# A change to a kernel

A Trainium2 kernel in raw Bass. Each change is traced through the code before it is run; then its result is given, and at the end why.

## The inputs

From the reference program:

~~~python
kernel_name = 'mk_gnn_preln_d1_gnn_r64_b75b6d'
_drawn_inputs = setup_inputs
def setup_inputs(seed: int=0):
    np.random.seed(seed)
    _w = jnp.asarray
    def _rec_inputs():
        import jax
        import jax.numpy as jnp
        _gk = jax.random.key(seed)
        x = -0.000202 + 1 * jax.random.normal(jax.random.fold_in(_gk, 1), (100000, 128), jnp.float32)
        src = jax.random.randint(jax.random.fold_in(_gk, 2), (50000,), 0, 100000, jnp.int32)
        dst = jax.random.randint(jax.random.fold_in(_gk, 3), (50000,), 0, 100000, jnp.int32)
        _o = jnp.argsort(dst, stable=True)
        src = src[_o]
        dst = dst[_o]
        edge_type_4 = jax.random.randint(jax.random.fold_in(_gk, 12), (50000,), 0, 4, jnp.int32)
        return (x, src, dst, edge_type_4)
    x, src, dst, edge_type_4 = _rec_inputs()
    def _L0_gnn_setup():
        import jax, jax.numpy as jnp
        import numpy as np
        N_NODES = 50000
        N_EDGES = 10000
        HIDDEN = 128
        EDGE_TYPES = 4
        key = jax.random.key(seed)
        ks = jax.random.split(key, 12)
        H, T = (HIDDEN, EDGE_TYPES)
        s1 = 1.0 / np.sqrt(2 * H)
        s2 = 1.0 / np.sqrt(H)
        return {'x': jax.random.normal(ks[0], (N_NODES, H), dtype=jnp.float32), 'edge_index': jax.random.randint(ks[1], (2, N_EDGES), 0, N_NODES, dtype=jnp.int64), 'edge_type': jax.random.randint(ks[2], (N_EDGES,), 0, T, dtype=jnp.int64), 'W1': jax.random.uniform(ks[3], (T, 2 * H, H), jnp.float32, -s1, s1), 'b1': jax.random.uniform(ks[4], (T, H), jnp.float32, -s1, s1), 'W2': jax.random.uniform(ks[5], (T, H, H), jnp.float32, -s2, s2), 'b2': jax.random.uniform(ks[6], (T, H), jnp.float32, -s2, s2), 'W_ih': jax.random.uniform(ks[7], (3 * H, H), jnp.float32, -s2, s2), 'W_hh': jax.random.uniform(ks[8], (3 * H, H), jnp.float32, -s2, s2), 'b_ih': jax.random.uniform(ks[9], (3 * H,), jnp.float32, -s2, s2), 'b_hh': jax.random.uniform(ks[10], (3 * H,), jnp.float32, -s2, s2)}
    _L0_gnn_all = _L0_gnn_setup()
    _L0_gnn_in = {k: v for k, v in _L0_gnn_all.items() if k in ('W1', 'b1', 'W2', 'b2', 'W_ih', 'W_hh', 'b_ih', 'b_hh')}
    del _L0_gnn_all
    return {'x': x, 'src': src, 'dst': dst, 'edge_type_4': edge_type_4, 'L0_gnn_W1': _L0_gnn_in['W1'], 'L0_gnn_b1': _L0_gnn_in['b1'], 'L0_gnn_W2': _L0_gnn_in['W2'], 'L0_gnn_b2': _L0_gnn_in['b2'], 'L0_gnn_W_ih': _L0_gnn_in['W_ih'], 'L0_gnn_W_hh': _L0_gnn_in['W_hh'], 'L0_gnn_b_ih': _L0_gnn_in['b_ih'], 'L0_gnn_b_hh': _L0_gnn_in['b_hh']}
def setup_inputs(seed=0):
    import zlib
    import numpy as np
    out = dict(_drawn_inputs(seed))
    spreads = {}
    factors = {'L0_gnn_b1': 27.024, 'L0_gnn_b2': 6.062, 'L0_gnn_b_hh': 4.909, 'L0_gnn_b_ih': 2.683}
    for name, (base, spread) in spreads.items():
        noise = np.random.default_rng([zlib.crc32(name.encode()), seed]).standard_normal(out[name].shape)
        drawn = base * np.exp(spread * noise) if base else spread * noise
        out[name] = jnp.asarray(drawn.astype(out[name].dtype))
    for name, factor in factors.items():
        out[name] = (out[name] * factor).astype(out[name].dtype)
    return out
~~~

## The kernel

This version passes the check below. Parts that the changes do not touch are left out, as marked.

~~~python
from contextlib import ExitStack
import concourse.bass as bass
from concourse import mybir
F32 = mybir.dt.float32
F32R = mybir.dt.float32r
BF16 = mybir.dt.bfloat16
I32 = mybir.dt.int32
ALU = mybir.AluOpType
ACT = mybir.ActivationFunctionType
AX_X = mybir.AxisListType.X
P = 128
D = 128
TYPES = 4
TILES = 4
GROUP = TILES * P
EPS = 1e-5
BIG = float(2 ** 100)
UNROLL = 4
HEAD = 8
BUCKETS = 32
HIST_PARTS = 4
PITCH = 144
ROW = D + 1
def groups_of(rows):
    return -(-rows // GROUP)
def due(value):
    return not isinstance(value, int) or value > 0
def within(g, count):
    return not isinstance(g, int) or 0 <= g < count
def uses(g, slot, ring, inc):
    return (g - slot) * (inc // ring) + inc
def pipeline(eng, count, first, last, step):
    end = (count - UNROLL) // UNROLL * UNROLL
    for i in range(first, HEAD):
        step(i, i % UNROLL)
    with eng.Fori(HEAD, end - UNROLL + 1, UNROLL) as i:
        for j in range(UNROLL):
            step(i + j, j)
    for i in range(end, count + last):
        step(i, i % UNROLL)
def gnn_layer(nc, x, edge_rows, dst_cols, dst_flat, types, W1, b1, W2, b2, WihT, WhhT, b_ih, b_hh, out):
    NODES = x.shape[0]
    NG = groups_of(NODES)
    EG = edge_rows.shape[1]
    ECOLS = EG * TILES
    EROWS = ECOLS * P
    DENSE = EROWS + 1
    messages = nc.dram_tensor("messages", (DENSE + NG * GROUP, PITCH), F32, kind="Internal").ap()
    starts_dram = nc.dram_tensor("starts", (BUCKETS * BUCKETS,), I32, kind="Internal").ap()
    ctx = ExitStack()
    with ctx:
        def sb(name, shape, dt=F32):
            return ctx.enter_context(nc.sbuf_tensor(name, shape, dt))
        def sem(name):
            return ctx.enter_context(nc.semaphore(name))
        iota_i = sb("iota_i", [P, P], I32)
        iota = sb("iota", [P, P])
        part_i = sb("part_i", [P, 3], I32)
        part = sb("part", [P, 3])
        ident = sb("ident", [P, P])
        tile_base_i = sb("tile_base_i", [P, NG * TILES], I32)
        tile_base = sb("tile_base", [P, NG * TILES])
        power = sb("power", [P, 2 * TILES])
        gathers_may_start = sb("gathers_may_start", [1, 1])
        ones128 = sb("ones128", [P, P])
        ones32 = ones128[:, 0:BUCKETS]
# ... lines 67 to 90 left out
        minus_big = sb("minus_big", [2 * TYPES, TYPES])
        dst_i = sb("dst_i", [P, ECOLS], I32)
        dst_f = sb("dst_f", [P, ECOLS])
        q_i = sb("q_i", [P, 2, ECOLS], I32)
        q_f = sb("q_f", [P, 2, ECOLS])
        block_mask = sb("block_mask", [P, 4])
        hist4 = sb("hist4", [P, 4, BUCKETS])
# ... lines 98 to 108 left out
        general = sb("general", [1, 1], I32)
        g_row = sb("g_row", [P, 1], I32)
# ... lines 111 to 134 left out
        shift = sb("shift", [P, 2, 2 * TILES])
        n_all = sb("n_all", [P, ECOLS * BUCKETS])
        taken = [0]
        def carve(ring, width):
            at = taken[0]
            taken[0] += ring * width
            return n_all[:, at:at + ring * width].rearrange("p (r w) -> p r w", r=ring)
# ... lines 142 to 151 left out
        n_out = carve(4, GROUP)
        n_win = sb("n_win", [P, 4, TILES, ROW])
        n_rel = sb("n_rel", [P, 2, TILES])
        n_h_hi = e_r_hi[:, 0, 0:2, :]
        n_h_lo = e_r_lo[:, 0, 0:2, :]
        n_a_hi = e_r_hi[:, 1, 0:2, :]
        n_a_lo = e_r_lo[:, 1, 0:2, :]
        half = ECOLS * BUCKETS // 2
        high_1h = n_all[:, 0:half].bitcast(BF16).rearrange("p (c b) -> p c b", b=BUCKETS)
        low_1h = n_all[:, half:2 * half].bitcast(BF16).rearrange("p (c b) -> p c b", b=BUCKETS)
        descend = n_all[:, 0:2 * ECOLS].bitcast(I32).rearrange("p (a c) -> p a c", a=2)
        descends = n_all[:, 2 * ECOLS:3 * ECOLS]
        g_all = n_out.rearrange("p r w -> p (r w)")
        g_blank = g_all[:, 0:TILES * PITCH].rearrange("p (k d) -> p k d", k=TILES)
        g_all = g_all[:, TILES * PITCH:]
        g_sum, g_dst, g_same, g_msg = (g_all[:, at:at + PITCH] for at in range(0, 4 * PITCH, PITCH))
        bank = [ctx.enter_context(nc.psum_tensor(f"bank{b}", [P, GROUP], F32)) for b in range(8)]
        s_weights = sem("s_weights")
# ... lines 170 to 178 left out
        s_hist = sem("s_hist")
        s_hist_ops = sem("s_hist_ops")
        s_start_mm = sem("s_start_mm")
        s_starts_i = sem("s_starts_i")
        s_starts_out = sem("s_starts_out")
        s_starts = sem("s_starts")
        s_descend = sem("s_descend")
        s_tiles_seen = sem("s_tiles_seen")
        s_odd_ops = sem("s_odd_ops")
        s_odd = sem("s_odd")
        s_odd_mm = sem("s_odd_mm")
        s_general = sem("s_general")
        g_zeroed = sem("g_zeroed")
        g_blanked = sem("g_blanked")
        g_cleared = sem("g_cleared")
        g_loaded = sem("g_loaded")
        g_spread = sem("g_spread")
        g_across = sem("g_across")
        g_samed = sem("g_samed")
        g_added = sem("g_added")
        g_indexed = sem("g_indexed")
        g_may = sem("g_may")
        g_fetched = sem("g_fetched")
        g_summed = sem("g_summed")
        g_scattered = sem("g_scattered")
        g_starts = sem("g_starts")
        e_staged = sem("e_staged")
        e_gated = sem("e_gated")
        e_gathered = [sem(f"e_gathered{s}") for s in range(2)]
        e_typed = [sem(f"e_typed{s}") for s in range(4)]
        e_stored = [sem(f"e_stored{s}") for s in range(4)]
        ln_ops = sem("ln_ops")
        e_var = sem("e_var")
        e_std = sem("e_std")
        e_recip = sem("e_recip")
        e_shift = sem("e_shift")
        e_normed = sem("e_normed")
        e_turned = sem("e_turned")
        e_hhi = sem("e_hhi")
        e_hlo = sem("e_hlo")
        e_oh = sem("e_oh")
# ... lines 220 to 253 left out
        N_WEIGHTS = 10
        N_SPLITS = 5
        LN_STEPS = 3
        block = ctx.enter_context(nc.Block())
        @block.sync
        def _(sp):
# ... lines 260 to 272 left out
            def edge_io(i, m):
                g, s = i + 2, (m + 2) % 4
                if within(g, EG):
                    if due(g - 3):
                        sp.wait_ge(e_oh, g - 3)
                    sp.dma_start(e_type[:, s, :], types[:, bass.ds(g * GROUP, GROUP)]
                                 .to_broadcast([2 * TYPES, GROUP])).then_inc(e_typed[s], 16)
                g, s = i - 3, (m - 3) % 4
                if within(g, EG):
                    sp.wait_ge(e_msged, g + 1)
                    sp.wait_ge(e_dsted, g + 1)
                    sp.dma_start(messages[bass.ds(g * GROUP, GROUP), 0:ROW].rearrange("(k p) d -> p k d", p=P),
                                 e_msg[:, s]).then_inc(e_stored[s], 16)
                if isinstance(i, int) and i == 5:
                    sp.wait_ge(s_hist, 1)
                    for n in range(2):
                        sp.dma_start(descend[:, n, :], dst_flat[n:n + EROWS].rearrange("(p c) -> p c", p=P)
                                     ).then_inc(s_descend, 16)
                if isinstance(i, int) and i == 7:
                    sp.wait_ge(s_starts_i, 1)
                    sp.dma_start(starts_dram.rearrange("(h l) -> h l", l=BUCKETS), starts_i[:]
                                 ).then_inc(s_starts_out, 16)
                    sp.wait_ge(s_starts_out, 16)
                    sp.dma_start(starts[:], starts_dram.rearrange("(a n) -> a n", a=1)).then_inc(s_starts, 16)
            pipeline(sp, EG, -2, 3, edge_io)
            for s in range(4):
                sp.wait_ge(e_stored[s], uses((EG - 1 - s) // 4 * 4 + s, s, 4, 16))
            sp.wait_ge(s_starts, 16)
            sp.wait_ge(s_general, 1)
            with sp.If(sp.value_load(general[:], min_val=0, max_val=1) > 0):
                with sp.Fori(0, NG) as g:
                    sp.wait_ge(g_blanked, g + 1)
                    sp.dma_start(messages[bass.ds(g * GROUP + DENSE, GROUP), :].rearrange("(k p) d -> p k d", p=P),
                                 g_blank).then_inc(g_cleared, 16)
                sp.dma_start(messages[DENSE - 1:DENSE, :], g_blank[0:1, 0, :]).then_inc(g_cleared, 16)
                with sp.Fori(0, ECOLS) as c:
                    sp.wait_ge(g_summed, c)
                    sp.dma_start(g_msg[:, 0:ROW], messages[bass.ds(c * P, P), 0:ROW]).then_inc(g_loaded, 16)
                sp.wait_ge(g_scattered, 16 * ECOLS)
                sp.wait_ge(g_starts, 1)
            TAIL = NODES - (NG - 1) * GROUP
            parts = [(k, min(P, TAIL - k * P)) for k in range(TILES) if TAIL > k * P]
            def node_io(i, m):
                g, s = i + 3, (m + 3) % 4
                if within(g, NG):
                    if due(g - 3):
                        sp.wait_ge(n_xhed, g - 3)
                    if isinstance(g, int) and g == NG - 1:
                        for k, rows in parts:
                            sp.dma_start(n_x[0:rows, s, k * D:(k + 1) * D],
                                         x[g * GROUP + k * P:g * GROUP + k * P + rows, :]).then_inc(n_loaded[s], 16)
                    else:
                        sp.dma_start(n_x[:, s, :].rearrange("p (k d) -> p k d", k=TILES),
                                     x[bass.ds(g * GROUP, GROUP), :].rearrange("(k p) d -> p k d", p=P)
                                     ).then_inc(n_loaded[s], 16)
                    if due(g - 3):
                        sp.wait_ge(n_summed, g - 3)
                    for k in range(TILES):
                        start = sp.value_load(starts[0:1, bass.ds(g * TILES + k, 1)],
                                              min_val=0, max_val=DENSE + NG * GROUP - P)
                        sp.dma_start(n_win[:, s, k, :], messages[bass.ds(start, P), 0:ROW]
                                     ).then_inc(n_windowed[s], 16)
                g, s = i - 2, (m - 2) % 4
                if within(g, NG):
                    sp.wait_ge(n_outed, g + 1)
                    if isinstance(g, int) and g == NG - 1:
                        for k, rows in parts:
                            sp.dma_start(out[g * GROUP + k * P:g * GROUP + k * P + rows, :],
                                         n_out[0:rows, s, k * D:(k + 1) * D]).then_inc(n_stored[s], 16)
                    else:
                        sp.dma_start(out[bass.ds(g * GROUP, GROUP), :].rearrange("(k p) d -> p k d", p=P),
                                     n_out[:, s, :].rearrange("p (k d) -> p k d", k=TILES)
                                     ).then_inc(n_stored[s], 16)
            pipeline(sp, NG, -3, 2, node_io)
            for s in range(4):
                last = (NG - 1 - s) // 4 * 4 + s
                extra = 16 * (len(parts) - 1) if last == NG - 1 else 0
                sp.wait_ge(n_stored[s], uses(last, s, 4, 16) + extra)
        @block.gpsimd
        def _(pool):
            nc.gpsimd.iota(iota_i[:], pattern=[[1, P]], base=0, channel_multiplier=0)
            nc.gpsimd.iota(tile_base_i[:], pattern=[[P, NG * TILES]], base=0, channel_multiplier=0)
            nc.gpsimd.iota(part_i[:, 0:1], pattern=[[0, 1]], base=0, channel_multiplier=1).then_inc(s_iota, 1)
            nc.gpsimd.memset(power[:], -0.5).then_inc(s_power, 1)
            pool.wait_ge(s_power, 1)
            def stage(g, s):
                nc.gpsimd.tensor_copy(rows_now[:, s, :], rows_all[:, bass.ds(g, 1), :]
                                      .rearrange("p a k -> p (a k)")).then_inc(e_staged, 1)
            pool.wait_ge(s_rows, 16)
            stage(0, 0)
            def gather(g, m):
                if within(g + 1, EG):
                    stage(g + 1, (m + 1) % 4)
                pool.wait_ge(e_staged, g + 1)
                if due(g):
                    pool.wait_ge(e_gated, g)
                if due(g - 1):
                    pool.wait_ge(e_normed, g - 1)
                nc.gpsimd.tensor_tensor(gathers_may_start[:], power[0:1, 0:1], power[0:1, 0:1],
                                        ALU.add).then_inc(e_gated, 1)
                for k in range(2 * TILES):
                    nc.gpsimd.indirect_dma_start(
                        e_x[:, m % 2, k, :], None, x,
                        bass.IndirectOffsetOnAxis(ap=rows_now[:, m % 4, k:k + 1], axis=0)
                    ).then_inc(e_gathered[m % 2], 16)
            pipeline(pool, EG, 0, 0, gather)
            def node_side(i, m):
                g, s = i - 1, (m - 1) % 2
                if within(g, NG):
                    pool.wait_ge(n_ded, g + 1)
                    pool.wait_ge(n_zed, g + 1)
                    if due(g - 1):
                        pool.wait_ge(n_back, g - 1)
                    nc.gpsimd.tensor_tensor(n_e[:, s, :], n_d[:, s, :], n_zc[:, s, :], ALU.mult).then_inc(n_eed, 1)
                g, s = i + 2, (m + 2) % 4
                if within(g, NG):
                    pool.wait_ge(n_var, g + 1)
                    if due(g - 1):
                        pool.wait_ge(n_normed, g - 1)
                    nc.gpsimd.tensor_tensor(rstd[:, s % 2, 0:TILES], var[:, s % 2, 0:TILES], power[:, 0:TILES],
                                            ALU.pow).then_inc(n_rstd, 1)
                    pool.wait_ge(n_rstd, g + 1)
                    nc.gpsimd.tensor_tensor(shift[:, s % 2, 0:TILES], minus_mean[:, s % 2, 0:TILES],
                                            rstd[:, s % 2, 0:TILES], ALU.mult).then_inc(n_shift, 1)
                g, s = i + 3, (m + 3) % 4
                if within(g, NG):
                    pool.wait_ge(n_windowed[s], uses(g, s, 4, 64))
                    if due(g - 1):
                        pool.wait_ge(n_seled, g - 1)
                    nc.gpsimd.tensor_tensor(
                        n_rel[:, s % 2, :], n_win[:, s, :, D:ROW].rearrange("p k a -> p (k a)"),
                        tile_base[:, bass.ds(g * TILES, TILES)], ALU.subtract).then_inc(n_reled, 1)
                g, s = i + 1, (m + 1) % 4
                if within(g, NG):
                    pool.wait_ge(n_normed, g + 1)
                    if due(g - 3):
                        pool.wait_ge(n_outed, g - 3)
                    nc.gpsimd.tensor_tensor(n_xh[:, s, :], n_h[:, s % 2, :], n_x[:, s, :], ALU.add).then_inc(n_xhed, 1)
            pool.wait_ge(s_general, 1)
            with pool.If(pool.value_load(general[:], min_val=0, max_val=1) > 0):
                pool.wait_ge(g_cleared, 16 * (NG + 1))
                with pool.Fori(0, ECOLS) as c:
                    pool.wait_ge(g_indexed, c + 1)
                    pool.wait_ge(g_scattered, 16 * c)
                    nc.gpsimd.tensor_tensor(gathers_may_start[:], power[0:1, 0:1], power[0:1, 0:1],
                                            ALU.add).then_inc(g_may, 1)
                    nc.gpsimd.indirect_dma_start(g_sum, None, messages,
                                                 bass.IndirectOffsetOnAxis(ap=g_row[:], axis=0)).then_inc(g_fetched, 16)
                    pool.wait_ge(g_summed, c + 1)
                    pool.wait_ge(g_may, 2 * c + 1)
                    nc.gpsimd.tensor_tensor(gathers_may_start[:], power[0:1, 0:1], power[0:1, 0:1],
                                            ALU.add).then_inc(g_may, 1)
                    nc.gpsimd.indirect_dma_start(messages, bass.IndirectOffsetOnAxis(ap=g_row[:], axis=0), g_sum,
                                                 None).then_inc(g_scattered, 16)
            pipeline(pool, NG, -3, 1, node_side)
        @block.vector
        def _(dve):
            chain = [0]
            def link(ins):
                chain[0] += 1
                ins.then_inc(s_prep, 1)
                dve.wait_ge(s_prep, chain[0])
            V = nc.vector
            dve.wait_ge(s_iota, 1)
            V.tensor_copy(iota[:], iota_i[:])
            V.tensor_copy(tile_base[:], tile_base_i[:])
            V.tensor_scalar(part_i[:, 1:2], part_i[:, 0:1], 5, None, ALU.arith_shift_right)
            V.memset(ones128[:], 1.0)
            V.tensor_scalar(r4_i[:], part_i[0:2 * TYPES, 0:1], TYPES - 1, None, ALU.bitwise_and)
            link(V.tensor_scalar(part_i[:, 2:3], part_i[:, 0:1], BUCKETS - 1, None, ALU.bitwise_and))
            V.tensor_copy(r4[:], r4_i[:])
            link(V.tensor_copy(part[:], part_i[:]))
            V.tensor_scalar(block_mask[:], iota[:, 0:4], part[:, 1:2], None, ALU.is_equal)
            V.tensor_scalar(same_high[:], iota[:, 0:BUCKETS], part[:, 2:3], None, ALU.is_equal)
            V.tensor_scalar(later_high[:], iota[:, 0:BUCKETS], part[:, 2:3], None, ALU.is_gt)
            V.tensor_scalar(pick[:], iota[0:2 * TYPES, 0:TYPES], r4[:], None, ALU.is_equal)
            V.tensor_scalar(upper[:, 0:1], part[0:2 * TYPES, 0:1], float(TYPES), None, ALU.is_lt)
            V.tensor_scalar(upper[:, 1:2], part[0:2 * TYPES, 0:1], float(TYPES), None, ALU.is_ge)
            link(V.tensor_scalar(ident[:], iota[:], part[:, 0:1], None, ALU.is_equal))
            link(V.tensor_scalar(minus_big[:], pick[:], BIG, -BIG, ALU.mult, ALU.add))
            link(V.tensor_scalar(minus_big[:], minus_big[:], upper[:, 0:1], None, ALU.mult))
            dve.wait_ge(s_weights, 16 * N_WEIGHTS)
            dve.wait_ge(s_split_hi, N_SPLITS)
# ... lines 456 to 459 left out
            link(V.tensor_tensor(bias_lo[:], bias[:], bias_hi[:].bitcast(F32), ALU.subtract))
            link(V.tensor_scalar(bias_parts[:], bias_hi[:].bitcast(F32), upper[:, 0:1], None, ALU.mult))
            link(V.scalar_tensor_tensor(out=bias_parts[:], in0=bias_lo[:].bitcast(F32), scalar=upper[:, 1:2],
                                        in1=bias_parts[:], op0=ALU.mult, op1=ALU.add))
            V.tensor_copy(bias2[:], bias_parts[:, 1, :])
            for t in range(TYPES):
                V.tensor_scalar(bias1[:, t, :], bias_parts[:, 0, :], pick[:, t:t + 1], minus_big[:, t:t + 1],
                                ALU.mult, ALU.add)
            link(V.tensor_tensor(bsum[:], bih[:], bhh[:], ALU.add))
            V.tensor_scalar(bneg[:], bsum[:], -1.0, None, ALU.mult).then_inc(s_const, 1)
            V.memset(odd[:], 0.0)
            dve.wait_ge(s_dst, 16)
            V.tensor_copy(dst_f[:], dst_i[:])
            V.tensor_scalar(q_i[:, 0, :], dst_i[:], 12, None, ALU.arith_shift_right)
            link(V.tensor_scalar(q_i[:, 1, :], dst_i[:], 7, BUCKETS - 1, ALU.arith_shift_right, ALU.bitwise_and))
            link(V.tensor_copy(q_f[:], q_i[:]))
            done = [0]
            def hist_link(ins):
                done[0] += 1
                ins.then_inc(s_hist_ops, 1)
                dve.wait_ge(s_hist_ops, done[0])
            def count_tiles(i):
                if 0 <= i < HIST_PARTS:
                    cols = slice(i * ECOLS // HIST_PARTS, (i + 1) * ECOLS // HIST_PARTS)
                    n = cols.stop - cols.start
                    for part_, onehot in enumerate((high_1h, low_1h)):
# ... lines 486 to 499 left out
                if i == 6:
# ... lines 501 to 508 left out
                    dve.wait_ge(s_odd_ops, 1)
                    V.tensor_reduce(odd[:, 0:1], descends, AX_X, ALU.add).then_inc(s_odd_ops, 1)
                    dve.wait_ge(s_odd_ops, 2)
                    V.tensor_reduce(odd_sum[:], odd[:], AX_X, ALU.add).then_inc(s_odd, 1)
                if i == 7:
                    dve.wait_ge(s_odd_mm, 1)
                    V.tensor_scalar(general[:], bank[7][0:1, 0:1], 1.5, None, ALU.is_gt).then_inc(s_general, 1)
            def ln_stats(count, slot, base, tile, finish):
                done = [base]
                def ln_link(ins):
                    done[0] = done[0] + 1
                    ins.then_inc(ln_ops, 1)
                    dve.wait_ge(ln_ops, done[0])
# ... lines 522 to 526 left out
                ln_link(V.tensor_tensor(diff[:, 0:count], bn[:, 0:count, 1], bn[:, 0:count, 4], ALU.subtract))
                V.tensor_scalar(minus_mean[:, slot, 0:count], pair[:, 0:count, 0], -0.5, None, ALU.mult)
                V.tensor_scalar(within_half[:, 0:count], pair[:, 0:count, 1], 1.0 / D, EPS, ALU.mult, ALU.add)
                ln_link(V.scalar_tensor_tensor(out=quarter[:, 0:count], in0=diff[:, 0:count], scalar=0.25,
                                               in1=diff[:, 0:count], op0=ALU.mult, op1=ALU.mult))
                V.tensor_tensor(var[:, slot, 0:count], within_half[:, 0:count], quarter[:, 0:count],
                                ALU.add).then_inc(finish, 1)
            def low_hidden(i, m, t):
                dve.wait_ge(e_rhi, 4 * i + t + 1)
                if t == 0 and due(i - 1):
                    dve.wait_ge(e_l2, i - 1)
                V.scalar_tensor_tensor(out=e_r_lo[:, m % 2, t, :], in0=bank[2 + t][:], scalar=0.0,
                                       in1=e_r_hi[:, m % 2, t, :].bitcast(F32), op0=ALU.max,
                                       op1=ALU.subtract).then_inc(e_rlo, 1)
            def edge_step(i, m):
# ... lines 542 to 550 left out
                if within(g, EG):
                    if due(g - 3):
                        dve.wait_ge(e_stored[s], uses(g - 4, s, 4, 16))
                    V.tensor_copy(e_msg[:, s, :, D:ROW].rearrange("p k a -> p (k a)"),
                                  dst_f[:, bass.ds(g * TILES, TILES)]).then_inc(e_dsted, 1)
                g, s = i + 1, (m + 1) % 4
                if within(g, EG):
                    dve.wait_ge(e_typed[s], uses(g, s, 4, 16))
                    if due(g - 3):
                        dve.wait_ge(e_l2, g - 3)
                    V.tensor_scalar(e_onehot[:, s, :], e_type[:, s, :], r4[:], None, ALU.is_equal).then_inc(e_oh, 1)
                if within(i, EG):
                    low_hidden(i, m, 0)
# ... lines 564 to 569 left out
                        V.tensor_tensor(e_h_lo[:, s % 2, half_, :], bank[half_][:],
                                        e_h_hi[:, s % 2, half_, :].bitcast(F32), ALU.subtract).then_inc(e_hlo, 1)
                if within(i, EG):
                    low_hidden(i, m, 2)
                    low_hidden(i, m, 3)
                g, s = i + 2, (m + 2) % 2
                if within(g, EG):
                    dve.wait_ge(e_gathered[s], uses(g, s, 2, 16 * 2 * TILES))
                    ln_stats(2 * TILES, s, g * LN_STEPS, lambda k: e_x[:, s, k, :], e_var)
                if isinstance(i, int):
                    count_tiles(i)
            pipeline(dve, EG, -2, 1, edge_step)
            dve.wait_ge(s_general, 1)
            with dve.If(dve.value_load(general[:], min_val=0, max_val=1) > 0):
                dve.wait_ge(s_starts, 16)
                V.tensor_scalar(starts[0:1, 0:NG * TILES], tile_base_i[0:1, :], DENSE, None, ALU.add).then_inc(g_starts, 1)
                V.memset(g_blank, 0.0).then_inc(g_zeroed, 1)
                dve.wait_ge(g_zeroed, 1)
                with dve.Fori(0, NG) as g:
                    dve.wait_ge(g_cleared, 16 * g)
                    V.tensor_scalar(g_blank[:, :, D], tile_base[:, bass.ds(g * TILES, TILES)], part[:, 0:1], None,
                                    ALU.add).then_inc(g_blanked, 1)
                with dve.Fori(0, ECOLS) as c:
                    dve.wait_ge(g_loaded, 16 * c + 16)
                    dve.wait_ge(g_scattered, 16 * c)
                    V.tensor_scalar(g_row[:], g_msg[:, D:ROW], float(DENSE), None, ALU.add).then_inc(g_indexed, 1)
                    V.tensor_scalar(g_dst[:, 0:P], ones128[:], g_msg[:, D:ROW], None, ALU.mult).then_inc(g_spread, 1)
                    dve.wait_ge(g_across, c + 1)
                    V.tensor_scalar(g_same[:, 0:P], bank[6][:, 0:P], g_msg[:, D:ROW], None,
                                    ALU.is_equal).then_inc(g_samed, 1)
                    dve.wait_ge(g_added, c + 1)
                    dve.wait_ge(g_fetched, 16 * c + 16)
                    V.tensor_tensor(g_sum[:, 0:D], g_sum[:, 0:D], bank[7][:, 0:D], ALU.add).then_inc(g_summed, 1)
            def node_step(i, m):
                g, s = i - 2, (m - 2) % 4
                if within(g, NG):
                    dve.wait_ge(n_back, g + 1)
                    if due(g - 3):
                        dve.wait_ge(n_stored[s], uses(g - 4, s, 4, 16))
                    V.tensor_tensor(n_out[:, s, :], n_xh[:, s, :], bank[7][:], ALU.subtract).then_inc(n_outed, 1)
                g, s = i - 1, (m - 1) % 2
# ... lines 611 to 628 left out
                if within(g, NG):
# ... lines 630 to 633 left out
                    V.scalar_tensor_tensor(out=n_t[:, s, :], in0=bank[4][:], scalar=bhh[:, 2:3], in1=n_r[:, s, :],
                                           op0=ALU.add, op1=ALU.mult).then_inc(n_ted, 1)
                g, s = i + 1, (m + 1) % 2
                if within(g, NG):
# ... lines 638 to 646 left out
                if within(g, NG):
                    dve.wait_ge(n_gate, 4 * g + 3)
                    dve.wait_ge(n_ted, g + 1)
                    V.tensor_tensor(n_t[:, s, :], bank[5][:], n_t[:, s, :], ALU.add).then_inc(n_ued, 1)
            pipeline(dve, NG, -2, 2, node_step)
        @block.scalar
        def _(act):
            A = nc.scalar
# ... lines 655 to 657 left out
            def high_hidden(i, m, t):
                act.wait_ge(e_l1, 4 * i + t + 1)
                A.activation(e_r_hi[:, m % 2, t, :], bank[2 + t][:], ACT.Relu).then_inc(e_rhi, 1)
# ... lines 661 to 697 left out
            def node_step(i, m):
# ... lines 699 to 726 left out
                if within(g, NG):
# ... lines 728 to 731 left out
                    for k in range(TILES):
                        cols = slice(k * D, (k + 1) * D)
                        last = A.activation(n_h[:, s % 2, cols], n_x[:, s, cols], ACT.Relu,
                                            scale=rstd[:, s % 2, k:k + 1], bias=shift[:, s % 2, k:k + 1])
                    last.then_inc(n_normed, 1)
            pipeline(act, NG, -2, 1, node_step)
        @block.tensor
        def _(pe):
            T = nc.tensor
            def product(o, w_hi, w_lo, v_hi, v_lo, start, stop, **kw):
                T.matmul(o, w_hi, v_hi, start=start, stop=False, **kw)
                T.matmul(o, w_hi, v_lo, start=False, stop=False, **kw)
                return T.matmul(o, w_lo, v_hi, start=False, stop=stop, **kw)
            def count_tiles(i):
                if i == 5:
                    pe.wait_ge(s_onehot_hist, HIST_PARTS)
                    pe.wait_ge(e_msged, i - 1)
                    T.matmul(bank[7][:, 0:P], high_1h[:, 0:4, :], low_1h[:, 0:4, :], start=True, stop=False)
                    with pe.Fori(1, ECOLS // 4 - 1) as c:
                        T.matmul(bank[7][:, 0:P], high_1h[:, bass.ds(c * 4, 4), :], low_1h[:, bass.ds(c * 4, 4), :],
                                 start=False, stop=False)
                    T.matmul(bank[7][:, 0:P], high_1h[:, ECOLS - 4:ECOLS, :], low_1h[:, ECOLS - 4:ECOLS, :],
                             start=False, stop=True).then_inc(s_hist, 1)
                    pe.wait_ge(s_hist_ops, 1)
                if i == 6:
                    pe.wait_ge(s_hist_ops, 4)
                    pe.wait_ge(e_msged, i - 1)
                    T.matmul(bank[7][0:BUCKETS, 0:BUCKETS], same_high[:], hist_before[:], start=True, stop=False)
                    T.matmul(bank[7][0:BUCKETS, 0:BUCKETS], later_high[:], hist_total[:], start=False, stop=True)
                    T.matmul(bank[7][0:BUCKETS, BUCKETS:2 * BUCKETS], same_high[:], hist[:], start=True,
                             stop=True).then_inc(s_start_mm, 1)
                    pe.wait_ge(s_tiles_seen, 1)
                if i == 7:
                    pe.wait_ge(s_odd, 1)
                    pe.wait_ge(e_msged, i - 1)
                    T.matmul(bank[7][0:1, 0:1], ones32[:, 0:1], odd_sum[:], start=True, stop=True).then_inc(s_odd_mm, 1)
                    pe.wait_ge(s_general, 1)
            pe.wait_ge(s_const, 1)
            def hidden(i, m, t):
                if due(i):
                    pe.wait_ge(e_rlo, 4 * (i - 1) + t + 1)
                o = bank[2 + t][:]
                T.matmul(o, bias1[:, t, :], e_onehot[:, m % 4, :], start=True, stop=False)
                for k in range(2):
                    cols = slice((2 * t + k) * D, (2 * t + k + 1) * D)
                    last = product(o, w1_hi[:, cols], w1_lo[:, cols], e_h_hi[:, m % 2, k, :],
                                   e_h_lo[:, m % 2, k, :], False, k == 1)
                last.then_inc(e_l1, 1)
            def edge_step(i, m):
                g, s = i - 1, (m - 1) % 2
                if within(g, EG):
                    pe.wait_ge(e_rlo, 4 * (g + 1))
                    if due(g):
                        pe.wait_ge(e_msg_ted, g)
                    T.matmul(bank[6][:], bias2[:], e_onehot[:, (m - 1) % 4, :], start=True, stop=False)
                    for t in range(TYPES):
                        last = product(bank[6][:], w2_hi[:, t * D:(t + 1) * D], w2_lo[:, t * D:(t + 1) * D],
                                       e_r_hi[:, s, t, :], e_r_lo[:, s, t, :], False, t == TYPES - 1)
                    last.then_inc(e_l2, 1)
                if within(i, EG):
# ... lines 792 to 809 left out
                g, s = i - 1, (m - 1) % 2
                if within(g, EG):
                    pe.wait_ge(e_msg_ted, g + 1)
                    if due(g):
                        pe.wait_ge(e_msged, g)
                    for k in range(TILES):
                        last = T.transpose(bank[7][:, k * D:(k + 1) * D], e_msg_t[:, s, k * P:(k + 1) * P], ident[:])
                    last.then_inc(e_back, 1)
            pipeline(pe, EG, -1, 1, edge_step)
            pe.wait_ge(e_msged, EG)
            with pe.If(pe.value_load(general[:], min_val=0, max_val=1) > 0):
                with pe.Fori(0, ECOLS) as c:
                    pe.wait_ge(g_spread, c + 1)
                    T.transpose(bank[6][:, 0:P], g_dst[:, 0:P], ident[:]).then_inc(g_across, 1)
                    pe.wait_ge(g_samed, c + 1)
                    pe.wait_ge(g_summed, c)
                    T.matmul(bank[7][:, 0:D], g_same[:, 0:P], g_msg[:, 0:D], start=True, stop=True).then_inc(g_added, 1)
            def gate(b, row, s, sources):
                cols = slice(row * D, (row + 1) * D)
                for n, source in enumerate(sources):
                    w_hi, w_lo, v_hi, v_lo = {"h": (whh_hi, whh_lo, n_h_hi, n_h_lo),
                                              "a": (wih_hi, wih_lo, n_a_hi, n_a_lo)}[source]
                    last = product(bank[b][:], w_hi[:, cols], w_lo[:, cols], v_hi[:, s, :], v_lo[:, s, :],
                                   n == 0, n == len(sources) - 1)
                last.then_inc(n_gate, 1)
            def node_step(i, m):
                if within(i, NG):
                    pe.wait_ge(n_hlo, i + 1)
                    pe.wait_ge(n_alo, i + 1)
                    if due(i):
                        pe.wait_ge(n_red, i)
# ... lines 841 to 875 left out
def kernel(**inputs):
    import numpy as np
    import concourse.bacc as bacc
    from concourse.bass_utils import run_bass_kernel_spmd
    src, dst, types = (np.asarray(inputs[n]) for n in ("src", "dst", "edge_type_4"))
# ... lines 881 to 903 left out
    args = [nc.dram_tensor(f"in_{name}", a.shape, mybir.dt.from_np(a.dtype), kind="ExternalInput").ap()
            for name, a in arrays.items()]
    out = nc.dram_tensor("out_0", arrays["x"].shape, F32, kind="ExternalOutput").ap()
# ... lines 907 to 910 left out
~~~

## The check

Each version is built for the chip and then run in the instruction-level simulator with its race detector on. The run must end, and the outputs must be finite and agree with the reference within bounds. A version can fail by a data race, a semaphore race, a deadlock, NaN or inf, wrong values, a read of memory that it has not written, or a refusal by the build. The simulator fills memory that was never written with NaN and refuses most reads of bytes that still belong to an earlier tile. The race detector takes semaphore waits and drains, with what follows from them, as order. Queue order serves between TensorE's matmuls and transposes, except in the row-tile case below; on another engine it does not order a compute instruction's write after an earlier compute instruction's read, whatever the distance. It also counts as data races, when nothing orders them, two engines on one PSUM bank and 32-partition quadrant, reads included; two matmuls from different row tiles of one tiling mode into one bank and quadrant; and two Pool instructions in which different Q7 cores both read or both write the same 16 partitions, the cores being counted from each operand's start partition. A wait on an engine's compute instruction covers its earlier compute instructions. Most reads of SBUF or PSUM bytes last written under another tensor's name are refused, padding included.

## Change 1, to the kernel above

~~~diff
--- before.py
+++ after.py
@@ -18,6 +18,7 @@
 UNROLL = 4
 HEAD = 8
 BUCKETS = 32
+HIST_UNROLL = 12
 HIST_PARTS = 4
 PITCH = 144
 ROW = D + 1
@@ -201,7 +202,6 @@
         g_fetched = sem("g_fetched")
         g_summed = sem("g_summed")
         g_scattered = sem("g_scattered")
-        g_starts = sem("g_starts")
         e_staged = sem("e_staged")
         e_gated = sem("e_gated")
         e_gathered = [sem(f"e_gathered{s}") for s in range(2)]
@@ -302,14 +302,13 @@
             with sp.If(sp.value_load(general[:], min_val=0, max_val=1) > 0):
                 with sp.Fori(0, NG) as g:
                     sp.wait_ge(g_blanked, g + 1)
-                    sp.dma_start(messages[bass.ds(g * GROUP + DENSE, GROUP), :].rearrange("(k p) d -> p k d", p=P),
-                                 g_blank).then_inc(g_cleared, 16)
-                sp.dma_start(messages[DENSE - 1:DENSE, :], g_blank[0:1, 0, :]).then_inc(g_cleared, 16)
+                    sp.dma_start(messages[bass.ds(g * GROUP + DENSE, GROUP), 0:ROW].rearrange("(k p) d -> p k d", p=P),
+                                 g_blank[:, :, 0:ROW]).then_inc(g_cleared, 16)
+                sp.dma_start(messages[DENSE - 1:DENSE, 0:ROW], g_blank[0:1, 0, 0:ROW]).then_inc(g_scattered, 16)
                 with sp.Fori(0, ECOLS) as c:
-                    sp.wait_ge(g_summed, c)
+                    sp.wait_ge(g_summed, c + 1)
                     sp.dma_start(g_msg[:, 0:ROW], messages[bass.ds(c * P, P), 0:ROW]).then_inc(g_loaded, 16)
-                sp.wait_ge(g_scattered, 16 * ECOLS)
-                sp.wait_ge(g_starts, 1)
+                sp.wait_ge(g_scattered, 16 * ECOLS + 16)
             TAIL = NODES - (NG - 1) * GROUP
             parts = [(k, min(P, TAIL - k * P)) for k in range(TILES) if TAIL > k * P]
             def node_io(i, m):
@@ -410,20 +409,24 @@
                     nc.gpsimd.tensor_tensor(n_xh[:, s, :], n_h[:, s % 2, :], n_x[:, s, :], ALU.add).then_inc(n_xhed, 1)
             pool.wait_ge(s_general, 1)
             with pool.If(pool.value_load(general[:], min_val=0, max_val=1) > 0):
-                pool.wait_ge(g_cleared, 16 * (NG + 1))
+                pool.wait_ge(g_cleared, 16 * NG)
+                pool.wait_ge(e_gated, EG)
+                nc.gpsimd.tensor_tensor(gathers_may_start[:], power[0:1, 0:1], power[0:1, 0:1],
+                                        ALU.add).then_inc(g_may, 1)
                 with pool.Fori(0, ECOLS) as c:
                     pool.wait_ge(g_indexed, c + 1)
-                    pool.wait_ge(g_scattered, 16 * c)
-                    nc.gpsimd.tensor_tensor(gathers_may_start[:], power[0:1, 0:1], power[0:1, 0:1],
-                                            ALU.add).then_inc(g_may, 1)
-                    nc.gpsimd.indirect_dma_start(g_sum, None, messages,
-                                                 bass.IndirectOffsetOnAxis(ap=g_row[:], axis=0)).then_inc(g_fetched, 16)
-                    pool.wait_ge(g_summed, c + 1)
+                    pool.wait_ge(g_scattered, 16 * c + 16)
                     pool.wait_ge(g_may, 2 * c + 1)
                     nc.gpsimd.tensor_tensor(gathers_may_start[:], power[0:1, 0:1], power[0:1, 0:1],
                                             ALU.add).then_inc(g_may, 1)
-                    nc.gpsimd.indirect_dma_start(messages, bass.IndirectOffsetOnAxis(ap=g_row[:], axis=0), g_sum,
-                                                 None).then_inc(g_scattered, 16)
+                    nc.gpsimd.indirect_dma_start(g_sum[:, 0:ROW], None, messages[:, 0:ROW],
+                                                 bass.IndirectOffsetOnAxis(ap=g_row[:], axis=0)).then_inc(g_fetched, 16)
+                    pool.wait_ge(g_summed, c + 2)
+                    pool.wait_ge(g_may, 2 * c + 2)
+                    nc.gpsimd.tensor_tensor(gathers_may_start[:], power[0:1, 0:1], power[0:1, 0:1],
+                                            ALU.add).then_inc(g_may, 1)
+                    nc.gpsimd.indirect_dma_start(messages[:, 0:ROW], bass.IndirectOffsetOnAxis(ap=g_row[:], axis=0),
+                                                 g_sum[:, 0:ROW], None).then_inc(g_scattered, 16)
             pipeline(pool, NG, -3, 1, node_side)
         @block.vector
         def _(dve):
@@ -582,16 +585,19 @@
             dve.wait_ge(s_general, 1)
             with dve.If(dve.value_load(general[:], min_val=0, max_val=1) > 0):
                 dve.wait_ge(s_starts, 16)
-                V.tensor_scalar(starts[0:1, 0:NG * TILES], tile_base_i[0:1, :], DENSE, None, ALU.add).then_inc(g_starts, 1)
+                V.tensor_scalar(starts[0:1, 0:NG * TILES], tile_base_i[0:1, :], DENSE, None,
+                                ALU.add).then_inc(g_summed, 1)
                 V.memset(g_blank, 0.0).then_inc(g_zeroed, 1)
                 dve.wait_ge(g_zeroed, 1)
-                with dve.Fori(0, NG) as g:
+                V.tensor_scalar(g_blank[:, :, D], tile_base[:, 0:TILES], part[:, 0:1], None,
+                                ALU.add).then_inc(g_blanked, 1)
+                with dve.Fori(1, NG) as g:
                     dve.wait_ge(g_cleared, 16 * g)
                     V.tensor_scalar(g_blank[:, :, D], tile_base[:, bass.ds(g * TILES, TILES)], part[:, 0:1], None,
                                     ALU.add).then_inc(g_blanked, 1)
                 with dve.Fori(0, ECOLS) as c:
                     dve.wait_ge(g_loaded, 16 * c + 16)
-                    dve.wait_ge(g_scattered, 16 * c)
+                    dve.wait_ge(g_scattered, 16 * c + 16)
                     V.tensor_scalar(g_row[:], g_msg[:, D:ROW], float(DENSE), None, ALU.add).then_inc(g_indexed, 1)
                     V.tensor_scalar(g_dst[:, 0:P], ones128[:], g_msg[:, D:ROW], None, ALU.mult).then_inc(g_spread, 1)
                     dve.wait_ge(g_across, c + 1)
@@ -747,9 +753,10 @@
                     pe.wait_ge(s_onehot_hist, HIST_PARTS)
                     pe.wait_ge(e_msged, i - 1)
                     T.matmul(bank[7][:, 0:P], high_1h[:, 0:4, :], low_1h[:, 0:4, :], start=True, stop=False)
-                    with pe.Fori(1, ECOLS // 4 - 1) as c:
-                        T.matmul(bank[7][:, 0:P], high_1h[:, bass.ds(c * 4, 4), :], low_1h[:, bass.ds(c * 4, 4), :],
-                                 start=False, stop=False)
+                    with pe.Fori(1, ECOLS // 4 - HIST_UNROLL, HIST_UNROLL) as c:
+                        for n in range(HIST_UNROLL):
+                            cols = bass.ds(c * 4 + n * 4, 4)
+                            T.matmul(bank[7][:, 0:P], high_1h[:, cols, :], low_1h[:, cols, :], start=False, stop=False)
                     T.matmul(bank[7][:, 0:P], high_1h[:, ECOLS - 4:ECOLS, :], low_1h[:, ECOLS - 4:ECOLS, :],
                              start=False, stop=True).then_inc(s_hist, 1)
                     pe.wait_ge(s_hist_ops, 1)
@@ -822,7 +829,7 @@
                     pe.wait_ge(g_spread, c + 1)
                     T.transpose(bank[6][:, 0:P], g_dst[:, 0:P], ident[:]).then_inc(g_across, 1)
                     pe.wait_ge(g_samed, c + 1)
-                    pe.wait_ge(g_summed, c)
+                    pe.wait_ge(g_summed, c + 1)
                     T.matmul(bank[7][:, 0:D], g_same[:, 0:P], g_msg[:, 0:D], start=True, stop=True).then_inc(g_added, 1)
             def gate(b, row, s, sources):
                 cols = slice(row * D, (row + 1) * D)
~~~

### Trace

1. Hunks in order.
 - (a) New constant `HIST_UNROLL = 12`.
 - (b) Semaphore `g_starts` goes.
 - (c) sp, general branch: blank stores and the `DENSE - 1` store narrow to `0:ROW`. The latter now raises `g_scattered`. The `g_msg` load waits `g_summed` c+1, and the final wait is `16 * ECOLS + 16`.
 - (d) Pool, general branch: waits `g_cleared` 16·NG and `e_gated` EG, adds one guard op on `gathers_may_start`, shifts the `g_scattered`, `g_summed` and `g_may` counts, and uses `0:ROW` in the gather and scatter.
 - (e) DVE, general branch: the `starts` write raises `g_summed`, trip 0 of the blank loop is peeled, and the `g_scattered` wait moves up by 16.
 - (f) PE histogram loop: unrolled by 12 into `bank[7]`.
 - (g) PE, general branch: `g_summed` c becomes c+1.

2. Histogram coverage (always executed). There are 50000 edges and GROUP is 512. The line making `edge_rows` is left out (`kernel`); rounding up gives EG = 98, ECOLS = 392, ECOLS // 4 = 98. Old loop: c = 1..96, with block 0 before and block 97 (columns 388..391) after. New loop: `pe.Fori(1, ECOLS // 4 - HIST_UNROLL, HIST_UNROLL)` is 1 to 86 exclusive in steps of 12: 1, 13, 25, 37, 49, 61, 73, 85, which is 8 trips. Is a block skipped or counted twice? Trip 1 does blocks 1..12, trip 49 does 49..60, the last does 85..96. That is 8·12 = 96 blocks, the old set. The exclusive stop agrees with `eng.Fori(HEAD, end - UNROLL + 1, UNROLL)`: there end = 92, the loop covers 8..91 and the tail starts at 92.

3. Histogram operands. `cols = bass.ds(c * 4 + n * 4, 4)` at c = 85, n = 11 starts at 384 and ends at 388, inside 392. Each operand is [P, 4, 32], 128 columns as before, BF16 on both sides. Flags: block 0 has `start=True`, middle ones neither, block 97 `stop=True`. By the Trainium skill's PSUM page the first matmul clears the bits, and later ones add where they are set; no other matmul lies between in this code, and a sum of small integers does not depend on order. `s_hist` rises once, on the last matmul, and `e_msged` still guards the bank. Closed.

4. Is the general branch entered on this data? `general` comes from `odd`, whose making is partly left out (`count_tiles`). The destinations are sorted and average 64 per 128-node tile, against a window of 128, so the branch is probably skipped; it is traced as if taken anyway.

5. `g_summed` shift. DVE increments are: `starts` write → 1, then trip c → c+2. sp loads `g_msg` for c = 0 at value 1, and for c = 1 at value 2, after trip 0's add. That add follows `g_added` 1, so the PE's read of `g_msg` and earlier DVE reads are past. For c = 391 it needs 392, the value after trip 390. Pool's scatter waits c+2: 2 at c = 0, 393 at c = 391, the final total. PE waits c+1 before overwriting `bank[7]`: trip c−1's reader. A single engine increments it, in sequence, so no wait can be met by the wrong increment.

6. Removed `g_starts`. Who orders the `starts` write before sp's `value_load(starts[...])` in the node phase? sp's first load waits `g_summed` ≥ 1, which is that write's own increment, and 392 trips guarantee it ran. DVE's write itself follows `s_starts` 16. Closed by `sp.wait_ge(g_summed, c + 1)`.

7. `g_scattered` shift. The `DENSE - 1` DMA gives 16. Pool's first scatter is issued only after `g_scattered` 16·0+16, so the two DMAs never share the semaphore in flight; this heeds the Trainium skill's DMA page, which warns against two in-flight DMAs on one semaphore. At c = 1 both DVE and pool need 32 (scatter 0 landed), at c = 391 6272, finally 6288 = 16·392+16, which sp awaits. DVE rewrites `g_row` only after scatter c−1, and pool refills `g_sum` likewise.

8. `g_cleared` now has only the NG blank stores. DVE's peeled write is blanked 1; sp stores group 0; g = 1 waits 16, then blanked 2; at g = NG−1 DVE waits 16(NG−1) and blanked reaches NG. sp's waits are 1..NG, so no trip is lost. Pool waits 16·NG. Does the row store read `g_blank` while it is rewritten? DVE writes no blank after the last increment, and the row store is issued after sp's wait for it. Reuse as `n_out` follows the node loads, which follow sp's 6288. Closed.

9. `g_may`. The added guard follows `e_gated` EG; the gather pipeline runs i = 0..97, giving 98 increments, so it is reached and orders the previous write of `gathers_may_start`. Value 1, then trip c waits 2c+1, makes 2c+2, waits 2c+2, makes 2c+3. At c = 391: 783, 784, 785. Each guard write waits for the one before it. Pool's old first guard had no such wait; now it has one.

10. Cyclic wait? Trip 0: sp loads at `g_summed` 1; DVE needs loaded 16 and scattered 16, both sp's; PE transposes on spread 1; pool gathers on indexed 1 and scattered 16; DVE adds on added 1 and fetched 16, making summed 2; pool scatters, making 32; sp loads c = 1. No cycle. sp's blank loop needs only DVE and precedes its message loop.

11. Narrowed width. Columns 129..143 of blank rows are no longer written; does anybody read them? Gather and scatter use `messages[:, 0:ROW]` and `g_sum[:, 0:ROW]`, node windows use `0:ROW`, and the `g_msg` load uses `0:ROW`. DVE adds `0:D`; column D comes from the gather. Shapes agree: [P, 4, 129] in the blank store, [1, 129] in the row store, [P, 129] in the indirect pair. Does an indirect AP with a row pitch of 144 and width of 129 keep the pitch? The Trainium skill does not say how the indexed step is formed; the AP itself carries a step of 144. This stays a small unknown, in a branch the data probably skips.

12. Weighing: the only change certain to run is the unrolled histogram, and it visits exactly blocks 1..96. The general branch's counters are consistent on first, middle and last trips. The riskiest new access is the sliced indirect gather and scatter on `messages[:, 0:ROW]`; its order is closed by `pool.wait_ge(g_scattered, 16 * c + 16)`, and its addressing rests on the AP's own row step. The forecast is a pass.

Verdict before the run: it passes the check (chance of passing: 86 in 100).

### Result

The version was refused by the build.

~~~text
AssertionError: indirect_dma_start: the indexed AP [[144, 150529], [1, 129]] (in_ when in_offset is given, out when out_offset is given) must be contiguous. The chip reads each indexed row at base + index * (product of the sizes after the offset axis) and ignores the AP's strides. Index a contiguous view instead, for example flatten the tensor and multiply the indices by the real row stride.
  line 914, in kernel: gnn_layer(nc, *args, out)
  line 350, in gnn_layer: @block.gpsimd
  line 422, in _: nc.gpsimd.indirect_dma_start(g_sum[:, 0:ROW], None, messages[:, 0:ROW],
~~~

## Trying a fix

The build refuses the indirect gather's `in_`, `messages[:, 0:ROW]`. Its AP `[[144, 150529], [1, 129]]` has 150529 rows, DENSE 50177 plus 196 · 512 node rows, with a step of 144 but a width of 129. The chip would form each row's address from index · 129, so the AP's step is ignored. The narrowing in the Pool loop set this off. The scatter's `out` has the same slip and would be refused next. Both need the contiguous 144-wide `messages`, paired with a full `g_sum`. A full gather reads columns 129..143, so the blank stores and the `DENSE - 1` store must write them again from `g_blank`, which its memset fills whole. Restoring these widths avoids rescaling `g_row` or changing PITCH for every row. The moved counts stay.

~~~diff
--- before.py
+++ after.py
@@ -303,7 +303,7 @@
                 with sp.Fori(0, NG) as g:
                     sp.wait_ge(g_blanked, g + 1)
-                    sp.dma_start(messages[bass.ds(g * GROUP + DENSE, GROUP), 0:ROW].rearrange("(k p) d -> p k d", p=P),
-                                 g_blank[:, :, 0:ROW]).then_inc(g_cleared, 16)
-                sp.dma_start(messages[DENSE - 1:DENSE, 0:ROW], g_blank[0:1, 0, 0:ROW]).then_inc(g_scattered, 16)
+                    sp.dma_start(messages[bass.ds(g * GROUP + DENSE, GROUP), :].rearrange("(k p) d -> p k d", p=P),
+                                 g_blank).then_inc(g_cleared, 16)
+                sp.dma_start(messages[DENSE - 1:DENSE, :], g_blank[0:1, 0, :]).then_inc(g_scattered, 16)
                 with sp.Fori(0, ECOLS) as c:
                     sp.wait_ge(g_summed, c + 1)
@@ -420,5 +420,5 @@
                     nc.gpsimd.tensor_tensor(gathers_may_start[:], power[0:1, 0:1], power[0:1, 0:1],
                                             ALU.add).then_inc(g_may, 1)
-                    nc.gpsimd.indirect_dma_start(g_sum[:, 0:ROW], None, messages[:, 0:ROW],
+                    nc.gpsimd.indirect_dma_start(g_sum, None, messages,
                                                  bass.IndirectOffsetOnAxis(ap=g_row[:], axis=0)).then_inc(g_fetched, 16)
                     pool.wait_ge(g_summed, c + 2)
@@ -426,6 +426,6 @@
                     nc.gpsimd.tensor_tensor(gathers_may_start[:], power[0:1, 0:1], power[0:1, 0:1],
                                             ALU.add).then_inc(g_may, 1)
-                    nc.gpsimd.indirect_dma_start(messages[:, 0:ROW], bass.IndirectOffsetOnAxis(ap=g_row[:], axis=0),
-                                                 g_sum[:, 0:ROW], None).then_inc(g_scattered, 16)
+                    nc.gpsimd.indirect_dma_start(messages, bass.IndirectOffsetOnAxis(ap=g_row[:], axis=0), g_sum,
+                                                 None).then_inc(g_scattered, 16)
             pipeline(pool, NG, -3, 1, node_side)
         @block.vector
~~~

Both indexed APs become the whole 144-wide tensor, the form that passed the build before. Columns 129..143 are written by the blank stores, fetched into `g_sum` and scattered back, so none is read unwritten. No count or allocation changes. What remains is a fault hidden behind the refusal, in the shifted `g_summed`, `g_scattered` and `g_may` waits or in the unrolled histogram; recounting them shows no gap, so a pass is likely. Chance of passing: 88 in 100.

The patched version passed the check.

The pass confirms that the build accepts whole-row indexing; the patched version was not run on a chip. The patch cures the fault for the check. It gives up the narrowing of all four DMAs, while the moved counts and the unrolled histogram stay. DENSE 50177 rests on the left-out line that makes `edge_rows`, and fits the message's row count. Whether the run entered the general branch is not shown, so the shifted counts there are not proven. The other printed indirect gather indexes the whole `x` and needs no mending.

## Why change 1 failed

The deciding rule comes from the build's message: an indexed AP must be contiguous, because a row's address is the index times the product of the sizes after the offset axis, and the AP's own strides are ignored. Before the change both indirect calls passed the whole `messages`, declared with width `PITCH`, so that product and the real row pitch agreed.

On a chip. The build refuses this version, so no program exists and nothing reaches a chip.

The trace in hindsight. Step 11 reached the right place and weighed it wrongly, as "a small unknown". It asked whether the indexed access keeps the row pitch, and answered "the AP itself carries a step of 144". Nothing printed supported that the indexed step comes from the AP's stride. Step 12 repeated the assumption as "its addressing rests on the AP's own row step".

The printed code gave a warning. Before the change the kernel passed full-width `messages` and a full-width `g_sum`, though only `ROW` columns carry anything that is used, and the other printed indirect gather indexes the whole `x`. The change was the first in the printed lines to index a view sliced by column.

Steps 11 and 12 also discounted the risk because the data probably skips the branch. The build checks the calls as it builds the branch, whether or not `general` is set at run time, so the change should not have been weighed by what is certain to run. The counts in steps 2 and 5 to 9 recount correctly.

To carry over. When a change touches the AP that an indirect DMA indexes, see that the AP is still contiguous. For a column slice, compare the row pitch with the product of the sizes after the offset axis. The build refuses an indexed AP that is not contiguous, even inside a branch that the data may never take.
